# A change to a kernel

A Trainium2 kernel in raw Bass. Each change is traced through the code before it is run; then its result is given, and at the end why.

## The inputs

From the reference program:

~~~python
kernel_name = 'mk_dlrm_tower_d1_rec_r8_151c11'
~~~

The reference program's inputs, by name, type and shape:

~~~text
r_dense_t: float32 [512, 256]
ids: int32 [512, 26]
tbl_0: float32 [12500, 64]
tbl_1: float32 [1000, 64]
tbl_2: float32 [12500, 64]
tbl_3: float32 [1000, 64]
tbl_4: float32 [1000, 64]
tbl_5: float32 [125000, 64]
tbl_6: float32 [125000, 64]
tbl_7: float32 [12500, 64]
tbl_8: float32 [125000, 64]
tbl_9: float32 [12500, 64]
tbl_10: float32 [1000, 64]
tbl_11: float32 [1250, 64]
tbl_12: float32 [1000, 64]
tbl_13: float32 [12500, 64]
tbl_14: float32 [1250, 64]
tbl_15: float32 [1000, 64]
tbl_16: float32 [12500, 64]
tbl_17: float32 [1000, 64]
tbl_18: float32 [1250, 64]
tbl_19: float32 [1000, 64]
tbl_20: float32 [1000, 64]
tbl_21: float32 [1000, 64]
tbl_22: float32 [1000, 64]
tbl_23: float32 [12500, 64]
tbl_24: float32 [12500, 64]
tbl_25: float32 [1000, 64]
W_top1: float32 [768, 512]
b_top1: float32 [512]
W_top2: float32 [512, 256]
b_top2: float32 [256]
W_top3: float32 [256, 1]
L0_rec_Wd: float32 [128, 256]
L0_rec_gd: float32 [128]
L0_rec_bd: float32 [128]
L0_rec_Ws: float32 [128, 64]
L0_rec_gs: float32 [128]
L0_rec_bs: float32 [128]
L0_rec_Wsi: float32 [32, 26]
L0_rec_gsi: float32 [32]
L0_rec_bsi: float32 [32]
L0_rec_Wl: float32 [512, 528]
L0_rec_gl: float32 [512]
L0_rec_bl: float32 [512]
~~~

## The kernel

This version passes the check below.

~~~python
from contextlib import ExitStack
import numpy as np
import concourse.bass as bass
from concourse import mybir
VOCAB = [12500, 1000, 12500, 1000, 1000, 125000, 125000, 12500, 125000, 12500, 1000, 1250, 1000,
         12500, 1250, 1000, 12500, 1000, 1250, 1000, 1000, 1000, 1000, 12500, 12500, 1000]
B, NF, D, E, PJ = 512, len(VOCAB), 64, 128, 32
DENSE, UO, USED, H1, H2 = 256, 512, 384, 512, 256
P = 128
NBLK = B // P
HALF = P // 2
NPAIR = HALF * NF // P
US = 512 // PJ
UNITS = HALF // US
NU = NBLK * UNITS
NCOL = PJ + 2
QG = PJ // 4
G8 = 8
NL = 5
ZA = 3 * QG * G8
ZF = NCOL * G8
SPAN = 6
EPS = 1e-5
COLS = [("lbq", NL), ("lgq", NL), ("lbp", NL), ("lgp", NL), ("lh", NL), ("bp", 1), ("gp", 1), ("bs", 1), ("gd", 1), ("bd", 1),
        ("gl", USED // P), ("bl", USED // P), ("b1", H1 // P), ("b2", H2 // P), ("w3", H2 // P)]
def chunk_samples(c):
    return (P * c) // NF, (P * c + P - 1) // NF
def last_pair(m):
    return (US * NF * (m + 1) - 1) // P
def unit_pairs(m):
    return range(last_pair(m - 1) + 1 if m else 0, last_pair(m) + 1)
def pairs_of_rows():
    k = np.arange(P)
    low = [8 * r for r in range(3)]
    p = np.where(k < 64, k // 2, np.where(k < 112, 8 + (k - 64) // 2, 16 + (k - 112) // 2))
    r = np.where(k < 64, 0, np.where(k < 112, 1, 2))
    q = np.array(low)[r][:, None] + 4 * (k % 2)[:, None] + np.arange(4)
    first = np.concatenate([np.repeat(p[:, None], 4, axis=1), (16 + k // 8)[:, None]], axis=1)
    second = np.concatenate([q, (24 + k % 8)[:, None]], axis=1)
    return first, second
def build(nc, tables, index, consts, small, ws_t, gs_row, wsi_rows, dense_t, wd_t, wl, wlx, w1, w2, out):
    F32, I32 = mybir.dt.float32, mybir.dt.int32
    ALU, ACT, AX = mybir.AluOpType, mybir.ActivationFunctionType, mybir.AxisListType
    with ExitStack() as ctx:
        def sb(name, shape, dt=F32):
            return ctx.enter_context(nc.sbuf_tensor(name, shape, dt))
        def sem(name):
            return ctx.enter_context(nc.semaphore(name))
        def bank(name):
            return ctx.enter_context(nc.psum_tensor(name, [P, 512], F32))
        zscr = nc.dram_tensor("zscr", (2, 4, UNITS, P, QG * G8), F32, kind="Internal").ap()
        zscr9 = nc.dram_tensor("zscr9", (2, UNITS, P, 2 * G8), F32, kind="Internal").ap()
        idx_in = sb("idx_in", [P, 2, NBLK * NPAIR * 2], I32)
        idx = sb("idx", [P, NBLK * NPAIR * 2], I32)
        const = sb("const", [P, P + NPAIR * SPAN + 2 * NL * PJ])
        cols = sb("cols", [P, sum(w for _, w in COLS)])
        ws_sb = sb("ws_sb", [P, E])
        gs_sb = sb("gs_sb", [P, E])
        wsi_sb = sb("wsi_sb", [P, NPAIR, PJ])
        dense_sb = sb("dense_sb", [P, DENSE // P, B])
        wd_sb = sb("wd_sb", [P, DENSE // P, E])
        wl_sb = sb("wl_sb", [P, NL, UO])
        wlx_sb = sb("wlx_sb", [PJ, UO])
        w1_sb = sb("w1_sb", [P, (USED + DENSE) // P, H1])
        w2_sb = sb("w2_sb", [P, H1 // P, H2])
        ident = const[:, 0:P]
        mask = const[:, P:P + NPAIR * SPAN].rearrange("p (c k) -> p c k", k=SPAN)
        picks = const[:, P + NPAIR * SPAN:].rearrange("p (a j k) -> p a j k", a=2, k=PJ)
        col = {}
        n = 0
        for name, width in COLS:
            col[name] = cols[:, n:n + width]
            n += width
        eps = sb("eps", [P, 1])
        ones = sb("ones", [P, P])
        wsm = sb("wsm", [P, 2])
        wsc = sb("wsc", [P, E])
        wscg = sb("wscg", [P, E])
        wsce = sb("wsce", [P, P])
        gbd = sb("gbd", [P, P])
        wsim = sb("wsim", [P, 2, NPAIR])
        wsic = sb("wsic", [P, NPAIR, PJ])
        wexp = sb("wexp", [P, NPAIR, SPAN, PJ])
        bias = sb("bias", [P, PJ])
        gg = sb("gg", [P, 3, NL])
        wlm = sb("wlm", [P, NL])
        wljunk = sb("wljunk", [P, 2, UO])
        wg = sb("wg", [P, NL, UO])
        beye = sb("beye", [P, 2, NL, PJ])
        bp64 = sb("bp64", [P, 1])
        w9 = sb("w9", [P, UO])
        w9c = sb("w9c", [P, UO])
        w9m = sb("w9m", [P, 2])
        wbraw = sb("wbraw", [P, UO])
        w1g = sb("w1g", [P, USED // P, H1])
        b1p = sb("b1p", [P, H1 // P])
        xstat = sb("xstat", [P, NBLK, 6])
        xmv = sb("xmv", [P, NBLK, 2])
        xsd = sb("xsd", [P, NBLK])
        xrs = sb("xrs", [P, NBLK])
        xn = sb("xn", [P, NBLK, E])
        xT = sb("xT", [P, B])
        xsum = sb("xsum", [P, B])
        rows = sb("rows", [P, NBLK * NPAIR, 2 * D])
        rowsT = sb("rowsT", [P, 2, 4, P])
        prod = sb("prod", [P, 4, 2 * D])
        evar = sb("evar", [P, 2, 8])
        esd = sb("esd", [P, 8])
        ers = sb("ers", [P, 8])
        srow = sb("srow", [P, 2, 4, 2 * D])
        vsb = sb("vsb", [P, 2, 512])
        t1 = sb("t1", [P, 2, 2, US, PJ])
        t2 = sb("t2", [P, 2, US, PJ])
        tss = sb("tss", [P, 2, US])
        tsd = sb("tsd", [P, 2, US])
        trs = sb("trs", [P, 2, US])
        T = sb("T", [P, 2, 2, HALF, NCOL])
        zs = sb("zs", [P, 2, ZF])
        zr = sb("zr", [P, 4 * UNITS, G8 * 4])
        zr4 = sb("zr4", [P, 4 * UNITS, G8])
        z9 = sb("z9", [P, 4 * UNITS, G8])
        ujunk = sb("ujunk", [P, UO])
        uss = sb("uss", [P, 1])
        usd = sb("usd", [P, 1])
        urs = sb("urs", [P, 1])
        un = sb("un", [P, USED])
        znT = sb("znT", [P, USED // P, P])
        h1 = sb("h1", [P, H1 // P, P])
        h2 = sb("h2", [P, H2 // P, P])
        ysb = sb("ysb", [1, B])
        pA = [bank("pA0"), bank("pA1")]
        pV = [bank("pV0"), bank("pV1")]
        pT = [bank("pT0"), bank("pT1")]
        pZ, pU = bank("pZ"), bank("pU")
        def upper_bank(k):
            return pA[0] if k == NBLK - 1 else pU
        def turn_bank(k):
            return {NBLK - 1: pA[1], NBLK - 2: pV[0]}.get(k, pU)
        def hidden_part(k, m):
            if k == NBLK - 1:
                return (pT[1], pV[1], pU, pZ)[m][:, 0:P]
            return (pT[0] if k == NBLK - 2 else pU)[:, P * m:P * (m + 1)]
        def hidden2_part(k, m):
            if k == NBLK - 1:
                return (pA[1], pT[0])[m][:, 0:P]
            return (pV[0] if k == NBLK - 2 else pU)[:, P * m:P * (m + 1)]
        def answer_bank(k):
            return {NBLK - 1: pA[0], NBLK - 2: pV[0]}.get(k, pU)
        ld_index, ld_const, ld_cols, ld_ws, ld_gs, ld_wsi = map(
            sem, ["ld_index", "ld_const", "ld_cols", "ld_ws", "ld_gs", "ld_wsi"])
        ld_dense, ld_wd, ld_wlx, ld_w1, ld_w2 = map(sem, ["ld_dense", "ld_wd", "ld_wlx", "ld_w1", "ld_w2"])
        ld_wl = [sem(f"ld_wl{i}") for i in range(NL)]
        idx_ready, fills_ready, wsc_ready, wsic_ready, wexp_ready = map(
            sem, ["idx_ready", "fills_ready", "wsc_ready", "wsic_ready", "wexp_ready"])
        wt_done, wt_sb, gm_done, gbd_ready = map(sem, ["wt_done", "wt_sb", "gm_done", "gbd_ready"])
        x_done, x_var, x_std, x_norm = map(sem, ["x_done", "x_var", "x_std", "x_norm"])
        xT_done, xT_sb, xsum_done, xsum_sb = map(sem, ["xT_done", "xT_sb", "xsum_done", "xsum_sb"])
        bias_done, bias_sb, beye_ready, wb_done, wb_sb, wrow_done, w9_ready, w_ready, wlm_sum, gg_ready, w9_sum, w9_mean, w9c_ready = map(
            sem, ["bias_done", "bias_sb", "beye_ready", "wb_done", "wb_sb", "wrow_done", "w9_ready", "w_ready", "wlm_sum", "gg_ready", "w9_sum", "w9_mean", "w9c_ready"])
        w1_ready, b1_done, b1_ready = map(sem, ["w1_ready", "b1_done", "b1_ready"])
        gathered = [sem(f"gathered{i}") for i in range(NU)]
        r_done, r_sb, g_done, e_mul, e_sum, e_var, e_std, e_rs, s_sb = map(
            sem, ["r_done", "r_sb", "g_done", "e_mul", "e_sum", "e_var", "e_std", "e_rs", "s_sb"])
        v_done, v_sb, y_done, t1_sb, t_sq, t_var, t_std, t_rs, t_sb, xcol_sb, xrow_sb = map(
            sem, ["v_done", "v_sb", "y_done", "t1_sb", "t_sq", "t_var", "t_std", "t_rs", "t_sb", "xcol_sb", "xrow_sb"])
        z_done, zs_sb, zr_sb = map(sem, ["z_done", "zs_sb", "zr_sb"])
        zw = [sem("zw0"), sem("zw1")]
        u_done, u_sq, u_std, u_rs, u_sb = map(sem, ["u_done", "u_sq", "u_std", "u_rs", "u_sb"])
        zT_done, zT_sb, h1_done, h1_sb, h2_done, h2_sb, o_done, o_sb, out_done = map(
            sem, ["zT_done", "zT_sb", "h1_done", "h1_sb", "h2_done", "h2_sb", "o_done", "o_sb", "out_done"])
        setup = sem("setup")
        block = ctx.enter_context(nc.Block())
        LAST = NBLK - 1
        U0, U1, MLP, TOP, ANS = UNITS + 3, UNITS + 4, UNITS + 5, UNITS + 6, UNITS + 7
        READS = 12
        def unit_rows(n):
            k, m = divmod(n, UNITS)
            pairs = unit_pairs(m)
            return NPAIR * k + pairs[0], len(pairs)
        def block_at(step, lag):
            k, m = divmod(step - lag, UNITS)
            return k if m == 0 and 0 <= k < LAST - 1 else None
        def tile_T(n):
            k, m = divmod(n, UNITS)
            return T[:, k % 2, :, US * m:US * (m + 1), :]
        def ahead(k):
            return UNITS - 2 if k == LAST else UNITS - 1
        def products(queue, k, units):
            a, z = 4 * units[0], 4 * (units[-1] + 1)
            for r, row, p, count in [(0, 0, 0, 64), (1, 64, 8, 48), (2, 112, 16, 16)]:
                src = zscr[k % 2, r].rearrange("m (s p) (h f) -> (p h) (m s) f", p=PJ, h=2)
                queue.dma_start(zr[row:row + count, a:z], src[2 * p:2 * p + count, a:z]).then_inc(zr_sb, 16)
        def singles(queue, k, units):
            a, z = 4 * units[0], 4 * (units[-1] + 1)
            src = zscr[k % 2, 3].rearrange("m (s p) (i g) -> (p i) (m s) g", p=PJ, g=G8)
            queue.dma_start(zr4[:, a:z], src[16 * QG:, a:z]).then_inc(zr_sb, 16)
            for r in range(2):
                src = zscr9[k % 2].rearrange("m (s p) (q g) -> q p (m s) g", p=PJ, q=2)
                queue.dma_start(z9[PJ * r:PJ * (r + 1), a:z], src[r][:, a:z]).then_inc(zr_sb, 16)
        @block.sync
        def _(sp):
            for dst, src, done in [(idx_in[:], index, ld_index), (ws_sb[:], ws_t, ld_ws), (const[:], consts, ld_const),
                                   (wsi_sb[:], wsi_rows, ld_wsi), (gs_sb[:], gs_row, ld_gs), (cols[:], small, ld_cols),
                                   (wd_sb[:], wd_t, ld_wd), (dense_sb[:], dense_t, ld_dense), (wlx_sb[:], wlx, ld_wlx)]:
                sp.dma_start(dst, src).then_inc(done, 16)
            for j in range(NL):
                if j % 2 == 0:
                    sp.wait_ge(r_done, 1 + j // 2)
                sp.dma_start(wl_sb[:, j, :], wl[:, j, :]).then_inc(ld_wl[j], 16)
            for c in range((USED + DENSE) // P):
                if c % 3 == 0:
                    sp.wait_ge(r_done, 4 + c // 3)
                first = P * c if P * c < USED else P * c + UO - USED
                sp.dma_start(w1_sb[:, c, :], w1[first:first + P, :]).then_inc(ld_w1, 16)
            sp.dma_start(w2_sb[:], w2.rearrange("(c p) n -> p c n", p=P)).then_inc(ld_w2, 16)
            for n in range(NU):
                k, m = divmod(n, UNITS)
                if m == 0 and k >= 2:
                    sp.wait_ge(zr_sb, 16 * READS * (k - 1))
                sp.wait_ge(zs_sb, n + 1)
                sp.dma_start(zscr[k % 2, :, m].rearrange("r p f -> p r f"),
                             zs[:, n % 2, 0:4 * QG * G8].rearrange("p (r f) -> p r f", r=4)).then_inc(zw[n % 2], 16)
                sp.dma_start(zscr9[k % 2, m], zs[:, n % 2, 4 * QG * G8:]).then_inc(zw[n % 2], 16)
                if m == ahead(k) - 1:
                    sp.wait_ge(zw[n % 2], 32 * (n // 2 + 1))
                    sp.wait_ge(zw[(n - 1) % 2], 32 * ((n - 1) // 2 + 1))
                    if k:
                        sp.wait_ge(u_done, k)
                    products(sp, k, range(0, m + 1))
                    singles(sp, k, range(0, m + 1))
                if m == UNITS - 1:
                    sp.wait_ge(zw[n % 2], 32 * (n // 2 + 1))
                    sp.wait_ge(zw[(n - 1) % 2], 32 * ((n - 1) // 2 + 1))
                    products(sp, k, range(ahead(k), UNITS))
                    if k < LAST:
                        singles(sp, k, range(ahead(k), UNITS))
            sp.wait_ge(o_sb, NBLK)
            sp.dma_start(out, ysb[:]).then_inc(out_done, 16)
            sp.wait_ge(out_done, 16)
        @block.gpsimd
        def _(pool):
            pool.wait_ge(idx_ready, 1)
            for n in range(NU):
                first, count = unit_rows(n)
                for j in range(first, first + count):
                    for h in range(2):
                        pool.indirect_dma_start(
                            out=rows[:, j, h * D:(h + 1) * D], out_offset=None, in_=tables,
                            in_offset=bass.IndirectOffsetOnAxis(ap=idx[:, 2 * j + h:2 * j + h + 1], axis=0),
                        ).then_inc(gathered[n], 16)
        @block.tensor
        def _(pe):
            mm = nc.tensor.matmul
            NK = (USED + DENSE) // P
            def transposes(n):
                first, count = unit_rows(n)
                if n >= 2:
                    pe.wait_ge(e_mul, n - 1)
                pe.wait_ge(gathered[n], 32 * count)
                for j in range(count):
                    got = nc.tensor.transpose(pA[n % 2][:, P * j:P * (j + 1)], rows[:, first + j, :], ident)
                got.then_inc(r_done, 1)
            def gram(n):
                _, count = unit_rows(n)
                pe.wait_ge(r_sb, n + 1)
                for j in range(count):
                    got = mm(pA[n % 2][:, P * j:P * (j + 1)], rowsT[:, n % 2, j, :], gbd[:], start=True, stop=True)
                got.then_inc(g_done, 1)
            def mix(n):
                m = n % UNITS
                pairs = unit_pairs(m)
                pe.wait_ge(s_sb, n + 1)
                if n:
                    pe.wait_ge(v_sb, n)
                for i, j in enumerate(pairs):
                    lo, hi = chunk_samples(j)
                    for u in range(lo // US, hi // US + 1):
                        a, z = max(lo, US * u), min(hi, US * (u + 1) - 1)
                        first = j == (US * NF * u) // P
                        for h in range(2):
                            got = mm(pV[(n - m + u) % 2][D * h:D * (h + 1), PJ * (a - US * u):PJ * (z + 1 - US * u)],
                                     srow[:, n % 2, i, D * h:D * (h + 1)], wexp[:, j, a - lo:z + 1 - lo, :],
                                     start=first, stop=j == last_pair(u), skip_group_check=True)
                got.then_inc(v_done, 1)
            def embed(n):
                pe.wait_ge(v_sb, n + 1)
                for h in range(2):
                    if n:
                        pe.wait_ge(t1_sb, 2 * (n - 1) + h + 1)
                    mm(pT[h][:], wscg[D * h:D * (h + 1), :], vsb[D * h:D * (h + 1), n % 2, :],
                       start=True, stop=True).then_inc(y_done, 1)
            def interact(n):
                k = n // UNITS
                t = tile_T(n)
                pe.wait_ge(t_sb, 2 * (n + 1))
                pe.wait_ge(xcol_sb, k + 1)
                if n:
                    pe.wait_ge(zs_sb, n)
                for g in range(G8):
                    for s in range(4):
                        h, i = s // 2, 2 * g + s % 2
                        got = mm(pZ[PJ * s:PJ * (s + 1), NCOL * g:NCOL * (g + 1)], t[:, h, i, 0:PJ], t[:, h, i, :],
                                 start=True, stop=True)
                got.then_inc(z_done, 1)
            def upper(k, part):
                if part[0] == 0:
                    if k and k != LAST:
                        pe.wait_ge(o_sb, k)
                    pe.wait_ge(zr_sb, 16 * READS * (k + 1))
                    pe.wait_ge(xrow_sb, k + 1)
                    if k == 0:
                        pe.wait_ge(w_ready, NL)
                        pe.wait_ge(w9c_ready, 1)
                for j in part:
                    if j < 4:
                        mm(upper_bank(k)[:], zr[:].rearrange("p a (g j) -> p (a g) j", j=4)[:, :, j], wg[:, j, :],
                           start=j == 0, stop=False)
                    elif j == 4:
                        mm(upper_bank(k)[:], zr4[:].rearrange("p a g -> p (a g)"), wg[:, j, :], start=False, stop=False)
                    else:
                        mm(upper_bank(k)[:], z9[:].rearrange("p a g -> p (a g)"), w9c[:],
                           start=False, stop=True).then_inc(u_done, 1)
            def turn(k):
                pe.wait_ge(u_sb, k + 1)
                for c in range(USED // P):
                    got = nc.tensor.transpose(turn_bank(k)[:, P * c:P * (c + 1)], un[:, P * c:P * (c + 1)], ident)
                got.then_inc(zT_done, 1)
            def hidden1_dense(k):
                if k < LAST - 1:
                    pe.wait_ge(zT_sb, k + 1)
                else:
                    pe.wait_ge(t1_sb, 2 * NU)
                if k == LAST:
                    pe.wait_ge(zs_sb, NU)
                    pe.wait_ge(u_sb, LAST)
                if k == 0:
                    pe.wait_ge(w1_ready, 1)
                for c in range(USED // P, NK):
                    for m in range(H1 // P):
                        mm(hidden_part(k, m), w1_sb[:, c, P * m:P * (m + 1)], dense_sb[:, c - USED // P, P * k:P * (k + 1)],
                           start=c == USED // P and (m == 0 or k == LAST), stop=False, skip_group_check=True)
            def hidden1(k):
                pe.wait_ge(zT_sb, k + 1)
                if k == LAST:
                    for m in range(H1 // P):
                        for c in range(USED // P):
                            got = mm(hidden_part(k, m), w1g[:, c, P * m:P * (m + 1)], znT[:, c, :],
                                     start=False, stop=c == USED // P - 1, skip_group_check=True)
                        got.then_inc(h1_done, 1)
                else:
                    for c in range(USED // P):
                        for m in range(H1 // P):
                            got = mm(hidden_part(k, m), w1g[:, c, P * m:P * (m + 1)], znT[:, c, :],
                                     start=False, stop=c == USED // P - 1, skip_group_check=True)
                            if c == USED // P - 1:
                                got.then_inc(h1_done, 1)
            def hidden2(k):
                if k == 0:
                    pe.wait_ge(ld_w2, 16)
                for m in range(H2 // P):
                    for c in range(H1 // P):
                        if m == 0 and (c == 0 or k == LAST):
                            pe.wait_ge(h1_sb, H1 // P * k + (c + 1 if k == LAST else H1 // P))
                        got = mm(hidden2_part(k, m), w2_sb[:, c, P * m:P * (m + 1)], h1[:, c, :],
                                 start=c == 0, stop=c == H1 // P - 1)
                    got.then_inc(h2_done, 1)
            def answer(k):
                for c in range(H2 // P):
                    if c == 0 or k == LAST:
                        pe.wait_ge(h2_sb, H2 // P * k + (c + 1 if k == LAST else H2 // P))
                    got = mm(answer_bank(k)[0:1, 0:P], col["w3"][:, c:c + 1], h2[:, c, :], start=c == 0, stop=c == H2 // P - 1)
                got.then_inc(o_done, 1)
            def x_turned():
                pe.wait_ge(x_norm, 1)
                pe.wait_ge(bias_sb, 1)
                for b in range(NBLK):
                    got = nc.tensor.transpose(pZ[:, P * b:P * (b + 1)], xn[:, b, :], ident)
                got.then_inc(xT_done, 1)
            def x_sums():
                pe.wait_ge(xT_sb, 1)
                mm(pU[64:65, :], ones[:, 0:1], xT[:], start=True, stop=True).then_inc(xsum_done, 1)
            def s_rows(part):
                if part[0] == 0:
                    pe.wait_ge(beye_ready, 1)
                    pe.wait_ge(xsum_sb, 1)
                for j in part:
                    pe.wait_ge(ld_wl[j], 16)
                    got = mm(pU[32:64, :], beye[:, 1, j, :], wl_sb[:, j, :], start=j == 0, stop=j == NL - 1)
                if part[-1] == NL - 1:
                    got.then_inc(wb_done, 1)
            def single_rows():
                pe.wait_ge(ld_wlx, 16)
                pe.wait_ge(wb_sb, 1)
                mm(pU[64:65, :], col["bp"][0:32, :], wlx_sb[:], start=True, stop=True)
                mm(pU[96:97, :], bp64[32:64, :], wbraw[32:64, :], start=True, stop=True).then_inc(wrow_done, 1)
            def hidden_bias():
                pe.wait_ge(ld_w1, 16 * NK)
                pe.wait_ge(w9_ready, 1)
                for m in range(H1 // P):
                    for c in range(USED // P):
                        got = mm(pU[:, m:m + 1], w1_sb[:, c, P * m:P * (m + 1)], col["bl"][:, c:c + 1],
                                 start=c == 0, stop=c == USED // P - 1)
                got.then_inc(b1_done, 1)
            pe.wait_ge(ld_const, 16)
            pe.wait_ge(wsc_ready, 1)
            nc.tensor.transpose(pA[0][:, 0:P], wsc[:], ident).then_inc(wt_done, 1)
            pe.wait_ge(wsic_ready, 1)
            pe.wait_ge(fills_ready, 1)
            mm(pZ[:, 0:PJ], ones[0:NF, :], wsic[0:NF, 0, :], start=True, stop=True).then_inc(bias_done, 1)
            pe.wait_ge(wt_sb, 1)
            mm(pA[1][:, 0:D], wsce[:], wsce[:, 0:D], start=True, stop=True).then_inc(gm_done, 1)
            pe.wait_ge(ld_dense, 16)
            pe.wait_ge(ld_wd, 16)
            for b in range(NBLK):
                for c in range(DENSE // P):
                    got = mm(pU[:, E * b:E * (b + 1)], dense_sb[:, c, P * b:P * (b + 1)], wd_sb[:, c, :],
                             start=c == 0, stop=c == DENSE // P - 1)
            got.then_inc(x_done, 1)
            pe.wait_ge(gbd_ready, 1)
            for n in range(NU + 1):
                if n < NU:
                    transposes(n)
                if n:
                    if n == 1:
                        pe.wait_ge(wexp_ready, 1)
                    mix(n - 1)
                if n < NU:
                    gram(n)
                if n == 0:
                    x_turned()
                if n == NU:
                    upper(LAST - 1, [2])
                if n:
                    embed(n - 1)
                if n == 0:
                    x_sums()
                if (k := block_at(n, MLP)) is not None:
                    turn(k)
                if (k := block_at(n, ANS)) is not None:
                    answer(k)
                if n >= 2:
                    interact(n - 2)
                if n == 3:
                    s_rows(range(0, 3))
                if n == 4:
                    s_rows(range(3, NL))
                if n == 5:
                    single_rows()
                if n == 6:
                    hidden_bias()
                if (k := block_at(n, TOP)) is not None:
                    hidden2(k)
                if (k := block_at(n, U0)) is not None:
                    upper(k, [0, 1, 2])
                if (k := block_at(n, U1)) is not None:
                    upper(k, [3, 4, 5])
                if (k := block_at(n, MLP)) is not None:
                    hidden1_dense(k)
                    hidden1(k)
                if n == NU - 1:
                    upper(LAST - 1, [0, 1])
                if n == NU:
                    upper(LAST - 1, [3, 4, 5])
            interact(NU - 1)
            hidden1_dense(LAST - 1)
            turn(LAST - 1)
            hidden1_dense(LAST)
            hidden1(LAST - 1)
            upper(LAST, range(0, NL + 1))
            hidden2(LAST - 1)
            turn(LAST)
            answer(LAST - 1)
            hidden1(LAST)
            hidden2(LAST)
            answer(LAST)
        @block.scalar
        def _(act):
            a = nc.scalar
            def turned_rows(n):
                _, count = unit_rows(n)
                if n >= 2:
                    act.wait_ge(g_done, n - 1)
                act.wait_ge(r_done, n + 1)
                a.copy(rowsT[:, n % 2, 0:count, :],
                       pA[n % 2][:, 0:P * count].rearrange("p (j r) -> p j r", r=P)).then_inc(r_sb, 1)
            def row_deviation(n):
                _, count = unit_rows(n)
                act.wait_ge(e_var, n + 1)
                a.activation(esd[:, 0:2 * count], evar[:, 1, 0:2 * count], ACT.Sqrt, bias=eps[:], scale=1.0).then_inc(e_std, 1)
            def mixed(n):
                if n >= 2:
                    act.wait_ge(y_done, 2 * (n - 1))
                act.wait_ge(v_done, n + 1)
                a.copy(vsb[:, n % 2, :], pV[n % 2][:]).then_inc(v_sb, 1)
            def squares(n):
                for h in range(2):
                    act.wait_ge(t1_sb, 2 * n + h + 1)
                    a.activation(t2[:, h], t1[:, n % 2, h], ACT.Square).then_inc(t_sq, 1)
            def deviations(n):
                for h in range(2):
                    act.wait_ge(t_var, 2 * n + h + 1)
                    a.activation(tsd[:, h], tss[:, h], ACT.Sqrt, bias=eps[:], scale=1.0 / PJ).then_inc(t_std, 1)
            def interactions(n):
                act.wait_ge(z_done, n + 1)
                if n >= 2:
                    act.wait_ge(zw[n % 2], 32 * (n // 2))
                got = pZ[:, 0:ZF].rearrange("p (g q) -> p g q", q=NCOL)
                a.copy(zs[:, n % 2, 0:ZA].rearrange("p (r g j) -> p g r j", g=G8, j=4),
                       got[:, :, 0:3 * QG].rearrange("p g (r j) -> p g r j", j=4))
                a.copy(zs[:, n % 2, ZA:].rearrange("p (q g) -> p g q", g=G8), got[:, :, 3 * QG:]).then_inc(zs_sb, 1)
            def x_columns(k):
                if k >= 2:
                    act.wait_ge(z_done, UNITS * (k - 1))
                for h in range(2):
                    src = xT[:, P * k:P * (k + 1)].rearrange("e (m h b g) -> e h m g b", m=UNITS, h=2, b=2)[:, h]
                    got = a.copy(T[:, k % 2, h, :, PJ].rearrange("e (m g b) -> e m g b", m=UNITS, b=2), src)
                got.then_inc(xcol_sb, 1)
            def x_row(k):
                if k:
                    act.wait_ge(u_done, k)
                a.copy(z9[64:65].rearrange("p a g -> p (a g)"), xsum[64:65, P * k:P * (k + 1)]).then_inc(xrow_sb, 1)
            def upper_norm(k):
                act.wait_ge(u_done, k + 1)
                a.activation(ujunk[:], upper_bank(k)[:], ACT.Square, accum_out=uss[:]).then_inc(u_sq, 1)
                act.wait_ge(u_sq, k + 1)
                a.activation(usd[:], uss[:], ACT.Sqrt, bias=eps[:], scale=1.0 / UO).then_inc(u_std, 1)
            def upper_scaled(k):
                act.wait_ge(u_rs, k + 1)
                if k:
                    act.wait_ge(zT_done, k)
                a.activation(un[:], upper_bank(k)[:, 0:USED], ACT.Copy, scale=urs[:]).then_inc(u_sb, 1)
            def upper_turned(k):
                act.wait_ge(zT_done, k + 1)
                if k:
                    act.wait_ge(h1_done, H1 // P * k)
                a.copy(znT[:], turn_bank(k)[:, 0:USED].rearrange("p (c n) -> p c n", n=P)).then_inc(zT_sb, 1)
            def relu1(k):
                if k == 0:
                    act.wait_ge(b1_ready, 1)
                for m in range(H1 // P):
                    if m == 0 or k == LAST:
                        act.wait_ge(h1_done, H1 // P * k + (m + 1 if k == LAST else H1 // P))
                    a.activation(h1[:, m, :], hidden_part(k, m), ACT.Relu, bias=b1p[:, m:m + 1]).then_inc(h1_sb, 1)
            def relu2(k):
                for m in range(H2 // P):
                    if m == 0 or k == LAST:
                        act.wait_ge(h2_done, H2 // P * k + (m + 1 if k == LAST else H2 // P))
                    a.activation(h2[:, m, :], hidden2_part(k, m), ACT.Relu, bias=col["b2"][:, m:m + 1]).then_inc(h2_sb, 1)
            def answered(k):
                act.wait_ge(o_done, k + 1)
                a.copy(ysb[0:1, P * k:P * (k + 1)], answer_bank(k)[0:1, 0:P]).then_inc(o_sb, 1)
            def weight_sums(part):
                for j in part:
                    act.wait_ge(ld_wl[j], 16)
                    if j >= 2:
                        act.wait_ge(wlm_sum, j - 1)
                    a.activation(wljunk[:, j % 2, :], wl_sb[:, j, :], ACT.Copy, accum_out=wlm[:, j:j + 1]).then_inc(wlm_sum, 1)
            def centred_weights(part):
                act.wait_ge(gg_ready, 1)
                for j in part:
                    a.activation(wg[:, j, :], wl_sb[:, j, :], ACT.Identity, bias=gg[:, 2, j:j + 1],
                                 scale=gg[:, 1, j:j + 1]).then_inc(w_ready, 1)
            def centred_rows():
                act.wait_ge(w9_ready, 1)
                act.wait_ge(wlm_sum, NL)
                a.activation(wljunk[:, 0, :], w9[:], ACT.Copy, accum_out=w9m[:, 0:1]).then_inc(w9_sum, 1)
                act.wait_ge(w9_sum, 1)
                a.activation(w9m[:, 1:2], w9m[:, 0:1], ACT.Copy, scale=-1.0 / UO).then_inc(w9_mean, 1)
                act.wait_ge(w9_mean, 1)
                a.activation(w9c[:], w9[:], ACT.Identity, bias=w9m[:, 1:2], scale=1.0).then_inc(w9c_ready, 1)
            act.wait_ge(fills_ready, 1)
            a.activation(esd[:, 0:1], eps[:], ACT.Sqrt)
            act.wait_ge(wt_done, 1)
            a.copy(wsce[:], pA[0][:, 0:P]).then_inc(wt_sb, 1)
            act.wait_ge(x_var, 1)
            a.activation(xsd[:], xmv[:, :, 1], ACT.Sqrt, bias=eps[:], scale=1.0).then_inc(x_std, 1)
            act.wait_ge(ld_cols, 16)
            for n in range(NU + 1):
                if n < NU:
                    turned_rows(n)
                if n == 0:
                    act.wait_ge(xT_done, 1)
                    a.activation(xT[:], pZ[:], ACT.Identity, bias=col["bd"], scale=col["gd"]).then_inc(xT_sb, 1)
                    act.wait_ge(xT_sb, 1)
                if n == UNITS * (n // UNITS) + 1 and n < NU:
                    x_columns(n // UNITS)
                if n:
                    mixed(n - 1)
                if (k := block_at(n, MLP)) is not None:
                    upper_scaled(k)
                if (k := block_at(n, TOP)) is not None:
                    relu1(k)
                if (k := block_at(n, ANS)) is not None:
                    relu2(k)
                if n < NU:
                    row_deviation(n)
                if n == 0:
                    act.wait_ge(xsum_done, 1)
                    a.copy(xsum[64:65, :], pU[64:65, :]).then_inc(xsum_sb, 1)
                    act.wait_ge(xsum_sb, 1)
                if n:
                    squares(n - 1)
                if (k := block_at(n, MLP)) is not None:
                    upper_turned(k)
                if (k := block_at(n, ANS)) is not None:
                    answered(k)
                if n >= 2:
                    interactions(n - 2)
                if n in (1, 2, 3):
                    weight_sums(range(2 * n - 2, min(2 * n, NL)))
                if n in (5, 6):
                    centred_weights(range(3 * n - 15, min(3 * n - 12, NL)))
                if n == 6:
                    centred_rows()
                if (k := block_at(n, U0)) is not None:
                    x_row(k)
                if n == NU - 1:
                    x_row(LAST - 1)
                if n:
                    deviations(n - 1)
                if (k := block_at(n, U1)) is not None:
                    upper_norm(k)
            upper_norm(LAST - 1)
            upper_scaled(LAST - 1)
            interactions(NU - 1)
            x_row(LAST)
            upper_turned(LAST - 1)
            act.wait_ge(zw[(NU - 1) % 2], 32 * ((NU - 1) // 2 + 1))
            act.wait_ge(zw[NU % 2], 32 * ((NU - 2) // 2 + 1))
            singles(act, LAST, range(ahead(LAST), UNITS))
            relu1(LAST - 1)
            upper_norm(LAST)
            upper_scaled(LAST)
            relu2(LAST - 1)
            upper_turned(LAST)
            answered(LAST - 1)
            relu1(LAST)
            relu2(LAST)
            answered(LAST)
        @block.vector
        def _(dve):
            v = nc.vector
            n_setup = [0]
            def then(ins):
                n_setup[0] += 1
                ins.then_inc(setup, 1)
                dve.wait_ge(setup, n_setup[0])
            def row_variance(n):
                first, count = unit_rows(n)
                dve.wait_ge(g_done, n + 1)
                v.tensor_tensor(prod[:, 0:count, :], pA[n % 2][:, 0:P * count].rearrange("p (j r) -> p j r", r=P),
                                rows[:, first:first + count, :], ALU.mult).then_inc(e_mul, 1)
                dve.wait_ge(e_mul, n + 1)
                v.tensor_reduce(out=evar[:, 0, 0:2 * count], in_=prod[:, 0:count, :].rearrange("p j (h d) -> p (j h) d", d=D),
                                op=ALU.add, axis=AX.X).then_inc(e_sum, 1)
                dve.wait_ge(e_sum, n + 1)
                v.tensor_scalar(evar[:, 1, 0:2 * count], evar[:, 0, 0:2 * count], 0.0, None, ALU.max).then_inc(e_var, 1)
            def scaled_rows(n):
                first, count = unit_rows(n)
                dve.wait_ge(e_std, n + 1)
                v.reciprocal(ers[:, 0:2 * count], esd[:, 0:2 * count]).then_inc(e_rs, 1)
                dve.wait_ge(e_rs, n + 1)
                if n >= 2:
                    dve.wait_ge(v_done, n - 1)
                v.tensor_tensor(srow[:, n % 2, 0:count, :].rearrange("p j (h d) -> p (j h) d", d=D),
                                rows[:, first:first + count, :].rearrange("p j (h d) -> p (j h) d", d=D),
                                ers[:, 0:2 * count].unsqueeze(2).to_broadcast([P, 2 * count, D]), ALU.mult).then_inc(s_sb, 1)
            def biased(n):
                if n >= 2:
                    dve.wait_ge(t_sb, 2 * (n - 1))
                for h in range(2):
                    dve.wait_ge(y_done, 2 * n + h + 1)
                    v.tensor_tensor(t1[:, n % 2, h], pT[h][:].rearrange("p (a b) -> p a b", b=PJ),
                                    bias[:].unsqueeze(1).to_broadcast([P, US, PJ]), ALU.add).then_inc(t1_sb, 1)
            def variances(n):
                for h in range(2):
                    dve.wait_ge(t_sq, 2 * n + h + 1)
                    v.tensor_reduce(out=tss[:, h], in_=t2[:, h], op=ALU.add, axis=AX.X).then_inc(t_var, 1)
            def normalised(n):
                if n >= 2 * UNITS:
                    dve.wait_ge(z_done, n - 2 * UNITS + 1)
                for h in range(2):
                    dve.wait_ge(t_std, 2 * n + h + 1)
                    v.reciprocal(trs[:, h], tsd[:, h]).then_inc(t_rs, 1)
                    dve.wait_ge(t_rs, 2 * n + h + 1)
                    v.tensor_tensor(tile_T(n)[:, h, :, 0:PJ], t1[:, n % 2, h],
                                    trs[:, h].unsqueeze(2).to_broadcast([P, US, PJ]), ALU.mult).then_inc(t_sb, 1)
            def upper_inverse(k):
                dve.wait_ge(u_std, k + 1)
                v.reciprocal(urs[:], usd[:]).then_inc(u_rs, 1)
            def columns():
                dve.wait_ge(ld_cols, 16)
                dve.wait_ge(bias_done, 1)
                v.tensor_scalar(bias[:], pZ[:, 0:PJ], col["bs"], None, ALU.mult).then_inc(bias_sb, 1)
                for j in range(NL):
                    got = v.tensor_scalar(beye[:, 0, j, :], picks[:, 0, j, :], col["lbq"][:, j:j + 1], None, ALU.mult)
                then(got)
                for j in range(NL):
                    got = v.scalar_tensor_tensor(out=beye[:, 1, j, :], in0=picks[:, 1, j, :], scalar=col["lbp"][:, j:j + 1],
                                                 in1=beye[:, 0, j, :], op0=ALU.mult, op1=ALU.add)
                got.then_inc(beye_ready, 1)
                then(v.tensor_tensor(gg[:, 0, :], col["lgq"], col["lgp"], ALU.mult))
                then(v.tensor_tensor(gg[:, 1, :], gg[:, 0, :], col["lh"], ALU.mult))
                v.tensor_scalar(bp64[:], col["bp"], float(E) / 2, None, ALU.mult)
            def s_rows():
                dve.wait_ge(wb_done, 1)
                v.tensor_copy(wbraw[32:64, :], pU[32:64, :]).then_inc(wb_sb, 1)
                v.tensor_scalar(w9[32:64, :], pU[32:64, :], col["gp"][32:64, :], None, ALU.mult)
                dve.wait_ge(ld_wlx, 16)
                v.tensor_scalar(w9[0:32, :], wlx_sb[:], col["gp"][0:32, :], None, ALU.mult)
            def weight_means():
                dve.wait_ge(wlm_sum, NL)
                v.scalar_tensor_tensor(out=gg[:, 2, :], in0=wlm[:], scalar=-1.0 / UO, in1=gg[:, 1, :],
                                       op0=ALU.mult, op1=ALU.mult).then_inc(gg_ready, 1)
            def single_rows():
                dve.wait_ge(wrow_done, 1)
                v.tensor_copy(w9[64:65, :], pU[64:65, :])
                v.tensor_copy(w9[96:97, :], pU[96:97, :]).then_inc(w9_ready, 1)
            def hidden_weights():
                dve.wait_ge(ld_w1, 16 * ((USED + DENSE) // P))
                for c in range(USED // P):
                    got = v.tensor_scalar(w1g[:, c, :], w1_sb[:, c, :], col["gl"][:, c:c + 1], None, ALU.mult)
                got.then_inc(w1_ready, 1)
            def hidden_bias():
                dve.wait_ge(b1_done, 1)
                v.tensor_tensor(b1p[:], pU[:, 0:H1 // P], col["b1"], ALU.add).then_inc(b1_ready, 1)
            v.memset(eps[:], EPS)
            v.memset(ones[:], 1.0).then_inc(fills_ready, 1)
            dve.wait_ge(ld_index, 16)
            v.tensor_tensor(idx[:], idx_in[:, 0, :], idx_in[:, 1, :], ALU.add).then_inc(idx_ready, 1)
            dve.wait_ge(ld_ws, 16)
            then(v.tensor_reduce(out=wsm[:, 0:1], in_=ws_sb[:], op=ALU.add, axis=AX.X))
            then(v.tensor_scalar(wsm[:, 1:2], wsm[:, 0:1], 1.0 / E, None, ALU.mult))
            n_setup[0] += 1
            v.tensor_scalar(wsc[:], ws_sb[:], wsm[:, 1:2], None, ALU.subtract).then_inc(setup, 1)
            dve.wait_ge(setup, n_setup[0])
            v.memset(gbd[:], 0.0).then_inc(wsc_ready, 1)
            dve.wait_ge(ld_wsi, 16)
            then(v.tensor_reduce(out=wsim[:, 0, :], in_=wsi_sb[:], op=ALU.add, axis=AX.X))
            then(v.tensor_scalar(wsim[:, 1, :], wsim[:, 0, :], 1.0 / PJ, None, ALU.mult))
            v.tensor_tensor(wsic[:], wsi_sb[:], wsim[:, 1, :].unsqueeze(2).to_broadcast([P, NPAIR, PJ]),
                            ALU.subtract).then_inc(wsic_ready, 1)
            v.memset(T[:, :, :, :, PJ + 1].rearrange("p k h i -> p (k h) i"), 1.0)
            v.memset(w9[:], 0.0)
            then(v.memset(z9[:], 0.0))
            v.memset(z9[96:97], 1.0)
            dve.wait_ge(gm_done, 1)
            for h in range(2):
                got = v.tensor_scalar(gbd[D * h:D * (h + 1), D * h:D * (h + 1)], pA[1][D * h:D * (h + 1), 0:D],
                                      1.0 / E, None, ALU.mult)
            got.then_inc(gbd_ready, 1)
            columns()
            dve.wait_ge(wsic_ready, 1)
            dve.wait_ge(ld_const, 16)
            for c in range(NPAIR):
                got = v.tensor_tensor(wexp[:, c], wsic[:, c, :].unsqueeze(1).to_broadcast([P, SPAN, PJ]),
                                      mask[:, c, :].unsqueeze(2).to_broadcast([P, SPAN, PJ]), ALU.mult)
            got.then_inc(wexp_ready, 1)
            dve.wait_ge(x_done, 1)
            for b in range(NBLK):
                got = v.bn_stats(xstat[:, b, :], pU[:, E * b:E * (b + 1)])
            then(got)
            for b in range(NBLK):
                got = v.bn_aggr(xmv[:, b, :], xstat[:, b, :])
            got.then_inc(x_var, 1)
            dve.wait_ge(ld_gs, 16)
            v.tensor_tensor(wscg[:], wsc[:], gs_sb[:], ALU.mult)
            dve.wait_ge(x_std, 1)
            then(v.reciprocal(xrs[:], xsd[:]))
            for b in range(NBLK):
                got = v.tensor_scalar(xn[:, b, :], pU[:, E * b:E * (b + 1)], xmv[:, b, 0:1], xrs[:, b:b + 1],
                                      ALU.subtract, ALU.mult)
            got.then_inc(x_norm, 1)
            for n in range(NU + 1):
                if n < NU:
                    row_variance(n)
                if (k := block_at(n, MLP)) is not None:
                    upper_inverse(k)
                if n:
                    biased(n - 1)
                if n < NU:
                    scaled_rows(n)
                if n:
                    variances(n - 1)
                    normalised(n - 1)
                if n == 4:
                    weight_means()
                    s_rows()
                if n == 5:
                    single_rows()
                if n == 6:
                    hidden_weights()
                    hidden_bias()
            upper_inverse(LAST - 1)
            upper_inverse(LAST)
def layout(inputs):
    a = {k: np.asarray(v) for k, v in inputs.items()}
    tables = np.concatenate([a[f"tbl_{f}"] for f in range(NF)], axis=0)
    first_row = np.concatenate([[0], np.cumsum(VOCAB)[:-1]]).astype(np.int32)
    r = np.arange(P * NPAIR)
    t, n = r // NF, r % NF
    half = np.arange(2)[:, None]
    sample = 2 * US * (t // US) + G8 * (2 * half + t % 2) + t % US // 2
    ids = a["ids"].reshape(NBLK, P, NF)[:, sample, n[None, :]].reshape(NBLK, 2, NPAIR, P)
    ids = ids.transpose(3, 0, 2, 1).reshape(P, NBLK * NPAIR * 2)
    offs = np.broadcast_to(first_row[n].reshape(NPAIR, P).T[:, None, :, None],
                           (P, NBLK, NPAIR, 2)).reshape(P, NBLK * NPAIR * 2)
    index = np.stack([ids, offs], axis=1).astype(np.int32)
    mask = np.zeros((P, NPAIR, SPAN), np.float32)
    for c in range(NPAIR):
        for p in range(P):
            mask[p, c, (P * c + p) // NF - chunk_samples(c)[0]] = 1.0
    lp, lq = pairs_of_rows()
    across = (lp // QG != lq // QG).astype(np.float32)
    picks = np.stack([np.eye(PJ, dtype=np.float32)[lp], np.eye(PJ, dtype=np.float32)[lq] * across[:, :, None]], axis=1)
    consts = np.concatenate([np.eye(P, dtype=np.float32), mask.reshape(P, -1), picks.reshape(P, -1)], axis=1)
    gsi, bsi = a["L0_rec_gsi"], a["L0_rec_bsi"]
    parts = {
        "lbq": bsi[lq], "lgq": gsi[lq], "lbp": bsi[lp], "lgp": gsi[lp], "lh": 0.5 + 0.5 * across,
        "bp": np.tile(bsi, 4)[:, None], "gp": np.tile(gsi, 4)[:, None],
        "bs": a["L0_rec_bs"][:, None],
        "gd": a["L0_rec_gd"][:, None], "bd": a["L0_rec_bd"][:, None],
        "gl": a["L0_rec_gl"][:USED].reshape(-1, P).T, "bl": a["L0_rec_bl"][:USED].reshape(-1, P).T,
        "b1": a["b_top1"].reshape(-1, P).T, "b2": a["b_top2"].reshape(-1, P).T,
        "w3": a["W_top3"].reshape(-1, P).T,
    }
    small = np.concatenate([parts[name] for name, _ in COLS], axis=1)
    ws_t = np.tile(a["L0_rec_Ws"].T, (2, 1))
    gs_row = np.broadcast_to(a["L0_rec_gs"][None, :], (P, E))
    wsi_rows = a["L0_rec_Wsi"].T[n].reshape(NPAIR, P, PJ).transpose(1, 0, 2)
    dense_t = a["r_dense_t"].T.reshape(DENSE // P, P, B).transpose(1, 0, 2)
    wd_t = a["L0_rec_Wd"].T.reshape(DENSE // P, P, E).transpose(1, 0, 2)
    pair = np.full((PJ, PJ), PJ * (PJ + 1) // 2)
    for p in range(PJ):
        for q in range(p):
            pair[p, q] = pair[q, p] = (p + 1) * p // 2 + q + 1
    wl_t = np.concatenate([a["L0_rec_Wl"].T, np.zeros((1, UO), np.float32)], axis=0)
    wl = wl_t[pair[lp, lq]]
    wlx = wl_t[[(p + 1) * p // 2 for p in range(PJ)]]
    return {"tables": tables, "index": index, "consts": consts, "small": small, "ws_t": ws_t, "gs_row": gs_row,
            "wsi_rows": wsi_rows, "dense_t": dense_t, "wd_t": wd_t, "wl": wl, "wlx": wlx,
            "w1": a["W_top1"], "w2": a["W_top2"]}
def kernel(**inputs):
    import concourse.bacc as bacc
    from concourse.bass_utils import run_bass_kernel_spmd
    nc = bacc.Bacc("TRN2", target_bir_lowering=False, num_devices=1)
    arrays, args = {}, []
    for name, a in layout(inputs).items():
        a = np.ascontiguousarray(a)
        arrays[f"in_{name}"] = a
        args.append(nc.dram_tensor(f"in_{name}", a.shape, mybir.dt.from_np(a.dtype), kind="ExternalInput").ap())
    out = nc.dram_tensor("out_y", (B, 1), mybir.dt.float32, kind="ExternalOutput").ap()
    build(nc, *args, out.rearrange("b a -> a b"))
    return run_bass_kernel_spmd(nc, [arrays], core_ids=[0]).results[0]["out_y"]
~~~

## The check

Each version is built for the chip and then run in the instruction-level simulator with its race detector on. The run must end, and the outputs must be finite and agree with the reference within bounds. A version can fail by a data race, a semaphore race, a deadlock, NaN or inf, wrong values, a read of memory that it has not written, or a refusal by the build. The simulator fills memory that was never written with NaN and refuses most reads of bytes that still belong to an earlier tile.

## Change 1, to the kernel above

~~~diff
--- before.py
+++ after.py
@@ -612,9 +612,9 @@
                     centred_weights(range(3 * n - 15, min(3 * n - 12, NL)))
                 if n == 6:
                     centred_rows()
-                if (k := block_at(n, U0)) is not None:
+                if (k := block_at(n, U0 - 1)) is not None:
                     x_row(k)
-                if n == NU - 1:
+                if n == NU - 2:
                     x_row(LAST - 1)
                 if n:
                     deviations(n - 1)
~~~

### Trace

1. The diff, in order.
 - Hunk line 1: in the scalar loop, `block_at(n, U0)` becomes `block_at(n, U0 - 1)` for `x_row(k)`. It touches `z9[64:65]`, `xsum[64:65]`, the wait on `u_done` and the increment of `xrow_sb`.
 - Hunk line 2: `n == NU - 1` becomes `n == NU - 2` for `x_row(LAST - 1)`. Same buffers and semaphores.

2. Constants. `NBLK` = 4, `NPAIR` = 64·26/128 = 13, `US` = 16, `UNITS` = 4, `NU` = 16, `LAST` = 3, `U0` = 7, `U1` = 8. Old trips: `x_row(0)` at 7, `x_row(1)` at 11, `x_row(2)` at 15. For lag 6, `divmod(n - 6, 4)` gives k = -1 at n = 2 (excluded by `0 <= k`), k = 0 at n = 6, k = 1 at n = 10, k = 2 at n = 14 (excluded by `k < LAST - 1`, which is 2). The second line supplies `x_row(2)` at 14. So each k is still issued once and in order, with `x_row(3)` after the loop as before; there is no doubled increment.

3. First trip, k = 0 at n = 6. No `u_done` wait applies. Is row 64 of `z9` already zero-filled, or could the fill land after this write? The fill is `then(v.memset(z9[:], 0.0))`, whose `then` makes the vector engine wait on `setup` for that very memset. Later in the same stream `x_var` is incremented, and the scalar engine runs `act.wait_ge(x_var, 1)` before its loop. The later `v.memset(z9[96:97], 1.0)` touches partition 96 only. The order stands at n = 6 as it did at 7.

4. The source: `xsum[64:65, :]` is written at n = 0 by the scalar engine, followed by `act.wait_ge(xsum_sb, 1)`. The read at n = 6 is six trips after that completion wait. Just before it at n = 6 stand `centred_weights` and `centred_rows`, which write `wg`, `wljunk`, `w9m` and `w9c`; none overlaps `z9` or `xsum`.

5. Middle trip, k = 1 at n = 10. Can this overwrite row 64 while block 0's matmul still reads it? The reader is the `z9` matmul of `upper(0, [3, 4, 5])`, at tensor step 8, with `.then_inc(u_done, 1)` attached. `x_row(1)` begins with `act.wait_ge(u_done, k)`, here 1, so the write follows the read's completion.

6. Could that wait now block too early and close a cycle? At n = 8 the scalar engine already passed `upper_norm(0)`, whose `act.wait_ge(u_done, k + 1)` is also value 1. At n = 10 the count is therefore already met, and the move adds no blocking.

7. Last moved trip, k = 2 at n = 14. It needs `u_done` = 2, from `upper(1, [3, 4, 5])` at tensor step 12. The scalar engine passed `upper_norm(1)` at n = 12 with the same value 2. Again nothing new blocks, and block 1's read of `z9` is complete before the write.

8. Does the earlier increment let a tensor wait pass for the wrong block? `upper(k)` waits `xrow_sb >= k + 1`, at tensor steps 7, 11 and 15 for k = 0, 1, 2. The second increment follows `u_done` = 1, which follows the wait for 1; the third follows `u_done` = 2, which follows the wait for 2. Only the scalar engine increments it. Each wait has one possible satisfying increment.

9. Other writers of `z9`. `singles` on the sync queue (and, for block 3's last two units, on the scalar queue) writes `z9[PJ * r:PJ * (r + 1), ...]`, r = 0 and 1, thus partitions 0 to 63. The scalar write is partition 64 only. An early `x_row(k)` may overlap those DMAs in time, but the bytes are disjoint. The sync queue's own guard, `sp.wait_ge(u_done, k)`, is unchanged, and `zr_sb` counts are untouched.

10. Values: `x_row(k)` takes columns `P * k:P * (k + 1)` of `xsum`, all final since n = 0, so an earlier copy carries the same data. The instruction's operands and shapes do not change, leaving nothing new for the build to judge.

11. Weighing: no fault was found. The riskiest access is the earlier overwrite of `z9[64:65]` at n = 10 and 14 against the previous block's matmul; `act.wait_ge(u_done, k)` closes it, and the earlier `upper_norm` waits show that it cannot deadlock. The forecast is that the version passes.

Verdict before the run: it passes the check (chance of passing: 97 in 100).

### Result

The version failed with a data race.

~~~text
PsumBankConflict: PSUM bank conflict (core 0): PE WRITE(pU) and the earlier DVE READ(pU) both use PSUM bank 7, partitions 0-31, and nothing orders them: the earlier instruction is DVE instruction #150 and engine PE is only synchronized with DVE instructions through #146.
Prior Instruction I-2443 : DVE TensorTensor wait:S[b1_done]>=1 out=[dt.float32@b1p_set:[[4, 128], [1, 4]]] in=[dt.float32@pU_set:[[512, 128], [1, 4]], dt.float32@cols_set+36:[[44, 128], [1, 4]]] op=AluOpType.add  update:S[b1_ready]++1
Current Instruction I-960 :  PE Matmult wait:S[w9c_ready]>=1 out=[dt.float32@pU_set:[[512, 128], [1, 512]]] in=[dt.float32@wg_set:[[2560, 128], [1, 512]], dt.float32@zr_set:[[512, 128], [4, 128]]] start_tensor_calc=True stop_tensor_calc=False tile_size=(128, 128) tile_position=(0, 0) 
  F
~~~

## Trying a fix

The message pairs the `wg` matmul of `upper(0, [0, 1, 2])`, tensor step 7, with `hidden_bias` on the vector engine, step 6: DVE #150 reads `pU` into `b1p`. Bank 7 is `pU`; PE knows DVE only through #146, just before the three `w1g` writes and #150 by count. Formerly `x_row(0)` ran at n = 7, after `row_deviation(7)` waited `e_var` >= 8, whose increment follows #150; `xrow_sb` carried that to PE. The first changed line moves `x_row(0)` to n = 6, where `e_var` >= 7 precedes #150. PE's other step-7 waits reach only `normalised(5)`. A direct wait on `b1_ready`, attached to that read, is needed before the first `pU` matmul. Blocks 1 and 2 still have `o_sb`.

~~~diff
--- before.py
+++ after.py
@@ -312,4 +312,5 @@
                         pe.wait_ge(w_ready, NL)
                         pe.wait_ge(w9c_ready, 1)
+                        pe.wait_ge(b1_ready, 1)
                 for j in part:
                     if j < 4:
~~~

`b1_ready` is incremented by the very read in the message, so `upper(0)` cannot write `pU` before it ends. The new risk is a cycle: that read needs `b1_done` and `ld_w1`, which come from tensor step 6 and loads gated by `r_done` 4 and 5, all before step 7. The semaphore rises once and is never reset. Blocks 1 and 2 wait on `o_sb`, after the last readers of `pU`. A pass is expected. Chance of passing: 95 in 100.

The patched version passed the check.

The run confirms that the direct wait on `b1_ready` orders the read before the overwrite, with both moved lines kept; the patched version was not run on a chip. It cures the fault and gives up no part of the change: `upper(0)` merely may not overlap the `b1p` read, which it never safely could. No run tested the two moved lines separately.

## Why change 1 failed

The rule comes from the message and from the Trainium skill's PSUM page: two engines on one bank and quadrant must be ordered by semaphore. Before the change that order came only by transit, since `xrow_sb` was raised after waits on later vector work. On a chip an overlap raises `PSUM_COLLISION`, and an early overwrite would corrupt `b1p`; neither was run.

The trace in hindsight. Step 8 asked only whether `xrow_sb` could be met for the wrong block, and found a single increment for each wait. That count holds, but the step assumed that the wait protects nothing but `z9`. Steps 3 to 9 likewise kept to what `x_row` itself touches, waits on or raises; no step visited `pU`, though `upper_bank(0)` returns it and step 8 named `upper(k)`.

In the failing version `relu1` is the only waiter on `b1_ready`, and it comes after `upper(0)`. Listing what stood ahead of `x_row(0)` on the scalar engine, before and after the move, would have shown `row_deviation(7)` and `squares(6)` dropping out, both of which wait for vector work of trip 7.

The finding of no fault in step 11 does not hold, and neither does its choice of the `z9[64:65]` overwrite as the riskiest access.

To carry over. When a signalling instruction moves earlier on its engine, list the waits and accesses that used to precede its increment and no longer do, and check every buffer the waiting engine touches after its wait, such as a reused PSUM bank, for an order that came only through them.
